# A change to a kernel

A Trainium2 kernel in raw Bass. Each change is traced through the code before it is run; then its result is given, and at the end why.

## The inputs

The reference program's inputs, by name, type and shape:

~~~text
x: float32 [32, 64, 256]
ctx_2048: float32 [32, 64, 256]
g_xattn: float32 [1]
g_ffn: float32 [1]
L0_xattn_Wi: float32 [768, 16]
L0_xattn_bi: float32 [16]
L0_xattn_Wf: float32 [768, 16]
L0_xattn_bf: float32 [16]
L0_xattn_ln_scale: float32 [256]
L0_ffn_gate_w: float32 [60, 256]
L0_ffn_shared_gate_w: float32 [1, 256]
L0_ffn_w13: float32 [60, 352, 256]
L0_ffn_w2: float32 [60, 256, 176]
L0_ffn_se_gate_up_w: float32 [1408, 256]
L0_ffn_se_down_w: float32 [256, 704]
~~~

## The kernel

This version passes the check below. Parts that the changes do not touch are left out, as marked.

~~~python
import concourse.bass as bass
from concourse import mybir
from contextlib import ExitStack
def flamingo_layer(nc, x, ctx, w_i, b_i, w_f, b_f, ln_scale, g_x, g_f,
                   router_w, w13, w2, se_w13, se_w2, consts, out):
    fp32, bf16, i32, u32 = mybir.dt.float32, mybir.dt.bfloat16, mybir.dt.int32, mybir.dt.uint32
    ALU, ACT, AX = mybir.AluOpType, mybir.ActivationFunctionType, mybir.AxisListType
    P = 128
    N, E = x.shape
    S = 64
    T = N // P
    NH = w_i.shape[1]
    DH = E // NH
    KC = E // P
    TG = P // NH
    G = T // TG
# ... lines 17 to 22 stand in the diff
    NE = NR - 1
    K4 = 4
    I2 = w13.shape[1] // KC
    I = I2 // 2
    IH = I // 2
    SUB = se_w13.shape[0] // P
    WB = 4
    NB = (N * K4 - NE) // P + NE
    NB += -NB % WB
    def done(t):
        return t + 1 + DEPTH
    def freed(t):
        return t + 1
    g_dram = nc.dram_tensor("g_dram", (2 * T, NH * S), fp32).ap()
    xT_dram = nc.dram_tensor("xT_dram", (T * P, E), fp32).ap()
    slot_x = nc.dram_tensor("slot_x", (NB * P, E), fp32).ap()
    slot_y = nc.dram_tensor("slot_y", (NB * P, E), fp32).ap()
    with ExitStack() as stack:
        def sb(name, shape, dt=fp32):
            return stack.enter_context(nc.sbuf_tensor(name, shape, dt))
        def sem(name):
            return stack.enter_context(nc.semaphore(name))
        bank = stack.enter_context(nc.psum_tensor("bank", [P, 8, 512], fp32))
        cst = sb("cst", [P, consts.shape[1]])
        at = 0
        ident, at = cst[:, at:at + P], at + P
        tri_seq, at = cst[:, at:at + P], at + P
        tri_all, at = cst[:, at:at + P], at + P
        HC = P // DH
        head_mask, at = cst[:, at:at + HC], at + HC
        neg_mask, at = cst[:, at:at + S], at + S
# ... lines 54 to 59 stand in the diff
        lnsc = sb("lnsc", [P, E])
        gx = sb("gx", [P, 1])
        x_all = sb("x_all", [P, T * E])
        ctx_all = sb("ctx_all", [P, T * E])
        stats = sb("stats", [P, T, 6])
        mv = sb("mv", [P, T * 2])
        rstd = sb("rstd", [P, T])
        gates = sb("gates", [P, T * NG])
        s_all = sb("s_all", [P, T * NH * S])
        qn = [sb(f"qn{p}", [P, E]) for p in range(2)]
        ct = [sb(f"ct{p}", [P, E]) for p in range(2)]
        qkT = [sb(f"qkT{p}", [P, 2 * KC, P]) for p in range(2)]
        qbd = [sb(f"qbd{p}", [P, KC, HC, P]) for p in range(2)]
        lf = sb("lf", [P, T * NH])
        fcum = sb("fcum", [P, T * NH])
        a_all = sb("a_all", [P, T * NH])
        m_all = sb("m_all", [P, T * NH])
# ... lines 77 to 90 stand in the diff
        rw = sb("rw", [P, KC, NR])
        gf = sb("gf", [P, 1])
        used = {}
        def within(big, n, rows=P):
            lo = used.get(big.name, 0)
            used[big.name] = lo + n
            assert lo + n <= big.shape[1]
            return big[0:rows, lo:lo + n]
        def old(n):
            return within(s_all, n)
        xn_all = old(T * E)
# ... lines 102 to 111 left out
        sgate = sb("sgate", [P, T])
        cnt = sb("cnt", [P, NE])
        cmp = within(gb[0], NE * T).rearrange("p (n t) -> p n t", t=T)
        nblk = sb("nblk", [P, NE])
        EP = 32
        ecum = [sb(f"ecum{p}", [P, EP + NE]) for p in range(2)]
        slotf = sb("slotf", [P, T, K4])
# ... lines 119 to 126 stand in the diff
        xT = [within(hq, E).rearrange("p (c s) -> p c s", s=P) for _ in range(2)]
        sg = [within(dd[1], I) for _ in range(2)]
        hb = [within(dd[1], I) for _ in range(2)]
# ... lines 130 to 137 stand in the diff
        qn_ready, tr_done, qkT_ready, qbd_ready = sem("qn_ready"), sem("tr_done"), sem("qkT_ready"), sem("qbd_ready")
        gates_done, scores_done = sem("gates_done"), sem("scores_done")
        gates_out, scores_out = sem("gates_out"), sem("scores_out")
        steps = {}
        def after(eng, step_sem, ins):
            steps[step_sem.name] = steps.get(step_sem.name, 0) + 1
            ins.then_inc(step_sem, 1)
            eng.wait_ge(step_sem, steps[step_sem.name])
        def paired(eng, step, first=0, last=T):
            with eng.Fori(first // 2, last // 2) as it:
                for p in range(2):
                    step(it * 2 + p, p)
        with nc.Block() as block:
            @block.sync
            def _(sp):
                sp.dma_start(cst[:, :], consts).then_inc(s_c, 16)
                xr = x.rearrange("(t p) e -> p t e", p=P)
                cr = ctx.rearrange("(t p) e -> p t e", p=P)
                for h in range(4):
                    r = slice(h * T // 4, (h + 1) * T // 4)
                    c = slice(h * T * E // 4, (h + 1) * T * E // 4)
                    sp.dma_start(x_all[:, c].rearrange("p (t e) -> p t e", e=E), xr[:, r, :]).then_inc(s_x, 16)
                for h in range(4):
                    r = slice(h * T // 4, (h + 1) * T // 4)
                    c = slice(h * T * E // 4, (h + 1) * T * E // 4)
                    sp.dma_start(ctx_all[:, c].rearrange("p (t e) -> p t e", e=E), cr[:, r, :]).then_inc(s_w, 16)
                def load_ctx(t, p):
                    sp.wait_ge(tr_done, freed(t))
                    sp.dma_start(ct[p][:, :], ctx[bass.ds(t * P, P), :]).then_inc(ctx_in[p], 16)
                paired(sp, load_ctx)
            @block.gpsimd
# ... lines 169 to 176 stand in the diff
            def _(dve):
                dve.sem_inc(qn_ready, DEPTH)
                dve.sem_inc(qbd_ready, DEPTH)
                dve.wait_ge(s_w, 16 * 10)
                nc.vector.tensor_tensor(wctx[:, :, :], wi_sb[:, KC:2 * KC, :], wi_sb[:, 2 * KC:3 * KC, :], ALU.add).then_inc(wctx_ready, 1)
                dve.wait_ge(s_x, 64)
                for t in range(T):
                    ins = nc.vector.bn_stats(out=stats[:, t, :], in_=x_all[:, t * E:(t + 1) * E])
                after(dve, dve_step, ins)
# ... lines 186 to 189 left out
                nc.vector.tensor_scalar(rstd[:, :], var, 1.0e-5, None, ALU.add).then_inc(rstd_in, 1)
                dve.wait_ge(rstd_sq, 1)
                after(dve, dve_step, nc.vector.reciprocal(rstd[:, :], rstd[:, :]))
                def norm(t, p):
                    dve.wait_ge(tr_done, freed(t))
                    nc.vector.tensor_scalar(qn[p][:, :], x_all[:, bass.ds(t * E, E)], mv[:, bass.ds(t * 2, 1)],
                                            rstd[:, bass.ds(t, 1)], ALU.subtract, ALU.mult).then_inc(qn_ready, 1)
                def spread(t, p):
                    dve.wait_ge(qkT_ready, done(t))
                    dve.wait_ge(scores_done, freed(t))
                    nc.vector.tensor_tensor(qbd[p][:, :, :, :],
                                            qkT[p][:, 0:KC, :].unsqueeze(2).to_broadcast([P, KC, HC, P]),
                                            head_mask.unsqueeze(1).unsqueeze(3).to_broadcast([P, KC, HC, P]),
                                            ALU.mult).then_inc(qbd_ready, 1)
                def step(t, p):
                    norm(t + 1, 1 - p)
                    spread(t, p)
                dve.wait_ge(s_c, 16)
# ... lines 208 to 210 left out
                spread(T - 1, 1)
            @block.scalar
            def _(act):
                act.sem_inc(qkT_ready, DEPTH)
                act.sem_inc(gates_out, DEPTH)
                act.sem_inc(scores_out, DEPTH)
                act.dma_start(wi_sb[:, :, 0:NH], w_i.rearrange("(c p) h -> p c h", p=P)).then_inc(s_w, 16)
                act.dma_start(wi_sb[:, :, NH:NG], w_f.rearrange("(c p) h -> p c h", p=P)).then_inc(s_w, 16)
                act.dma_start(bias_bc[:, 0:NH], b_i.partition_broadcast(P)).then_inc(s_w, 16)
# ... lines 220 to 233 stand in the diff
                    act.wait_ge(tr_done, done(t))
                    act.wait_ge(scores_done, freed(t))
                    nc.scalar.activation(qkT[p][:, :, :], bank[:, 4 + p, :].rearrange("p (c s) -> p c s", s=P),
                                         ACT.Copy).then_inc(qkT_ready, 1)
                def copy_out(t, p):
                    act.wait_ge(gates_done, done(t))
                    nc.scalar.activation(gates[:, bass.ds(t * NG, NG)], bank[:, 6 + p, 0:NG], ACT.Copy).then_inc(gates_out, 1)
                    act.wait_ge(scores_done, done(t))
                    dst = s_all[:, bass.ds(t * NH * S, NH * S)].rearrange("p (c m) -> p c m", c=KC)
                    nc.scalar.activation(dst, bank[:, 2 * p:2 * p + 2, :], ACT.Copy).then_inc(scores_out, 1)
                def step(t, p):
                    copy_qkT(t + 1, 1 - p)
                    copy_out(t, p)
# ... lines 247 to 297 left out
        with nc.Block() as block:
            @block.vector
            def _(dve):
# ... lines 301 to 312 left out
                while sh < S:
                    to = scan[1 - k][:, :, PAD:PAD + S] if 2 * sh < S else gcum[:, :, :]
                    ins = nc.vector.tensor_tensor(to, scan[k][:, :, PAD:PAD + S],
# ... lines 316 to 323 left out
            def _(act):
                act.wait_ge(z_ready, 1)
                after(act, act_step, nc.scalar.activation(sc, sc, ACT.Exp))
                nc.scalar.activation(sc, sc, ACT.Ln, bias=1.0).then_inc(l_ready, 1)
                act.wait_ge(m_ready, 1)
                nc.scalar.activation(m_all[:, :], m_all[:, :], ACT.Exp, scale=-1.0).then_inc(em_ready, 1)
                nc.scalar.activation(gx[:, :], gx[:, :], ACT.Tanh)
            @block.tensor
            def _(pe):
                pe.wait_ge(lf_ready, 1)
                nc.tensor.matmul(bank[:, 0, 0:T * NH], tri_seq, lf[:, :], start=True, stop=True).then_inc(f_done, 1)
# ... lines 335 to 343 left out
            def _(sp):
                sp.wait_ge(g_ready, 1)
                gd = g_dram.rearrange("(g t b) (h s) -> g b t h s", g=G, b=2, s=S)
                for g in range(G):
                    for b in range(2):
                        for t in range(TG):
                            sp.dma_start(gd[g, b, t, :, :], gcum[t * NH:(t + 1) * NH, 2 * g + b, :]).then_inc(g_out, 16)
                sp.wait_ge(g_out, 16 * 2 * T)
# ... lines 352 to 475 stand in the diff
        with nc.Block() as block:
            @block.vector
            def _(dve):
                dve.sem_inc(xn_ready, DEPTH)
                for t in range(T):
                    ins = nc.vector.bn_stats(out=stats[:, t, :], in_=x_all[:, t * E:(t + 1) * E])
                after(dve, dve_step, ins)
                for t in range(T):
                    ins = nc.vector.bn_aggr(out=mv[:, 2 * t:2 * t + 2], in_=stats[:, t, :])
                after(dve, dve_step, ins)
                var = mv[:, :].rearrange("p (t c) -> p t c", c=2)[:, :, 1]
                nc.vector.tensor_scalar(rstd[:, :], var, 1.0e-5, None, ALU.add).then_inc(r5_in, 1)
# ... lines 488 to 490 left out
                def norm(t, p):
                    dve.wait_ge(xT_done, freed(t))
                    dve.wait_ge(xn_kept, freed(t))
                    nc.vector.tensor_scalar(qn[p][:, :], x_all[:, bass.ds(t * E, E)], mv[:, bass.ds(t * 2, 1)],
                                            rstd[:, bass.ds(t, 1)], ALU.subtract, ALU.mult).then_inc(xn_ready, 1)
                paired(dve, norm)
            @block.gpsimd
            def _(pool):
                pool.sem_inc(xn_kept, DEPTH)
                def keep(t, p):
                    pool.wait_ge(xn_ready, done(t))
                    pool.tensor_copy(xn_all[:, bass.ds(t * E, E)], qn[p][:, :]).then_inc(xn_kept, 1)
                paired(pool, keep)
            @block.scalar
# ... lines 505 to 510 stand in the diff
                    for p in range(2):
                        t = it * 2 + p
                        act.wait_ge(xT_done, done(t))
                        act.wait_ge(lg_done, freed(t))
                        act.wait_ge(xT_st[p], it * 16)
                        nc.scalar.activation(qkT[p][:, 0:KC, :], bank[:, 4 + p, 0:E].rearrange("p (c s) -> p c s", s=P),
                                             ACT.Copy).then_inc(xT_copied, 1)
                        act.wait_ge(lg_done, done(t))
                        nc.scalar.activation(lg_all[:, bass.ds(t * NR, NR)], bank[:, 6 + p, 0:NR], ACT.Copy).then_inc(lg_out, 1)
            @block.sync
            def _(sp):
                with sp.Fori(0, T // 2) as it:
                    for p in range(2):
                        t = it * 2 + p
                        sp.wait_ge(xT_copied, done(t))
                        sp.dma_start(xT_dram[bass.ds(t * P, P), :], qkT[p][:, 0:KC, :].rearrange("p c s -> p (c s)")).then_inc(xT_st[p], 16)
            @block.tensor
# ... lines 528 to 534 stand in the diff
                    for c in range(KC):
                        ins = nc.tensor.transpose(bank[:, 4 + p, c * P:(c + 1) * P], qn[p][:, c * P:(c + 1) * P], ident)
                    ins.then_inc(xT_done, 1)
                def logits(t, p):
                    pe.wait_ge(xT_copied, done(t))
                    pe.wait_ge(lg_out, freed(t))
                    for c in range(KC):
                        ins = nc.tensor.matmul(bank[:, 6 + p, 0:NR], qkT[p][:, c, :], rw[:, c, :], start=(c == 0), stop=(c == KC - 1))
                    ins.then_inc(lg_done, 1)
                def step(t, p):
                    transposes(t + 1, 1 - p)
                    logits(t, p)
# ... lines 547 to 555 left out
        with nc.Block() as block:
            @block.vector
            def _(dve):
# ... lines 559 to 570 left out
                for k in range(K4):
                    ins = nc.vector.tensor_tensor(tn(oh[k]), iota_e.unsqueeze(1).to_broadcast([P, T, NE]),
# ... lines 573 to 614 left out
                for b in range(2):
                    r = slice(b * HB * NE, (b + 1) * HB * NE)
                    ins = nc.vector.tensor_tensor(pos[:, r], pos[:, r], bank[:, b, 0:HB * NE], ALU.add)
# ... lines 618 to 625 left out
            def _(act):
                act.wait_ge(e_in, 1)
                nc.scalar.activation(prob, prob, ACT.Exp)
                nc.scalar.activation(wk[:, :], wk[:, :], ACT.Exp)
                nc.scalar.activation(sgate[:, :], sgate[:, :], ACT.Exp, scale=-1.0)
                nc.scalar.activation(gf[:, :], gf[:, :], ACT.Tanh).then_inc(e_out, 1)
            @block.tensor
            def _(pe):
                pe.wait_ge(oh_ready, 1)
                for b in range(2):
                    for k, lhs in enumerate((tri_b, ones_b)):
                        for q in range(K4):
                            ins = nc.tensor.matmul(bank[:, 2 * k + b, 0:HB * NE], lhs[:, :], oh[q][:, b * HB * NE:(b + 1) * HB * NE],
                                                   start=(q == 0), stop=(q == K4 - 1))
                ins.then_inc(rank_done, 1)
                pe.wait_ge(eob_ready, 1)
                nc.tensor.matmul(bank[0:1, 4, 0:P], eob[:, 0:1], ident, start=True, stop=True).then_inc(eobT_done, 1)
        scattered = sem("scattered")
        xs_in = [sem(f"xs_in{p}") for p in range(2)]
        sgu_done, ssg_ready, sh_ready, shT_done, shT_ready, sy_done, sy_out = (
            sem(n) for n in ("sgu_done", "ssg_ready", "sh_ready", "shT_done", "shT_ready", "sy_done", "sy_out"))
# ... lines 647 to 651 left out
        def turn(p):
            for c in range(2):
                ins = nc.tensor.transpose(bank[0:IH, 4 + p, c * P:(c + 1) * P], hb[p][:, c * IH:(c + 1) * IH], ident)
            return ins
        def down(p, ybank, w, at_w, first, last):
            for c in range(2):
                ins = nc.tensor.matmul(bank[:, ybank, 0:E], hT[p][:, c, :], w[:, at_w + c * E:at_w + (c + 1) * E],
                                       start=(first and c == 0), stop=(last and c == 1))
            return ins
        NS = SUB * T
# ... lines 662 to 668 stand in the diff
                        c = t * K4 + k
                        pool.indirect_dma_start(slot_x[:, :], bass.IndirectOffsetOnAxis(slotu[:, c:c + 1], 0),
                                                xn_all[:, t * E:(t + 1) * E], None).then_inc(scattered, 16)
                pool.wait_ge(scattered, 16 * T * K4)
            @block.sync
            def _(sp):
                def load(t, p):
                    sp.dma_start(xT[p][:, :, :].rearrange("p c s -> p (c s)"), xT_dram[bass.ds(t * P, P), :]).then_inc(xs_in[p], 16)
                load(0, 0)
                load(1, 1)
                with sp.Fori(1, T // 2) as it:
                    for p in range(2):
                        sp.wait_ge(sgu_done, (it - 1) * (2 * SUB) + p * SUB + SUB + DEPTH)
                        load(it * 2 + p, p)
            @block.tensor
            def _(pe):
# ... lines 685 to 690 stand in the diff
                    pe.wait_ge(sh_ready, freed(s))
                    up(s, j % 2, xT[j // SUB], se13[:, j % SUB, :], 0).then_inc(sgu_done, 1)
                def pe_turn(s, j):
                    pe.wait_ge(sh_ready, done(s))
                    pe.wait_ge(shT_ready, freed(s))
                    turn(j % 2).then_inc(shT_done, 1)
                def pe_down(s, t, j):
                    if j % SUB == 0:
                        pe.wait_ge(sy_out, freed(t))
                    pe.wait_ge(shT_ready, done(s))
# ... lines 701 to 703 left out
                def body(it, lag):
                    for j in range(R):
                        s = it * R + j
                        pe_up(s, j, it + 1)
                        if lag or j >= 1:
                            pe_turn(s - 1, (j - 1) % R)
                        if lag or j >= 2:
                            t2 = it * 2 + (j - 2) // SUB if j >= 2 else it * 2 - 1
                            pe_down(s - 2, t2, (j - 2) % R)
# ... lines 713 to 731 left out
                def step(s, p):
                    silu(s + 1, 1 - p)
                    copy_hT(s, p)
# ... lines 735 to 739 left out
            def _(dve):
# ... lines 741 to 746 left out
                def keep(t, p):
                    dve.wait_ge(sy_done, done(t * SUB + SUB - 1))
                    xs = x_all[:, bass.ds(t * E, E)]
# ... lines 750 to 767 left out
        with nc.Block() as block:
# ... lines 769 to 803 left out
            def _(pe):
# ... lines 805 to 828 left out
                def body(it, lag, lead=True):
                    for b in range(WB):
                        i = it * WB + b
                        if lead or b < WB - 1:
                            rows(i + 1, (b + 1) % WB, it + 1 if b < WB - 1 else it + 2)
                        pe_up(i, b, it + 1)
                        if lag or b >= 1:
                            pe_turn(i - 1, (b - 1) % WB)
                        if lag or b >= 2:
                            pe_down(i - 2, (b - 2) % WB, it + 1 if b >= 2 else it)
# ... lines 839 to 847 left out
            def _(act):
# ... lines 849 to 865 left out
                def body(it, lag, again):
                    for b in range(WB):
                        i = it * WB + b
                        silu(i, b)
                        if lag or b >= 1:
                            copy_hT(i - 1, (b - 1) % WB)
                        if lag or b >= 2:
                            rounds = (it if b >= 2 else it - 1) if again or b >= 2 and lag else None
                            copy_y(i - 2, (b - 2) % WB, rounds)
# ... lines 875 to 882 left out
            def _(dve):
                dve.sem_inc(bx_ready, DEPTH)
                dve.sem_inc(bh_ready, DEPTH)
                def copy_x(i, b):
                    dve.wait_ge(bx_done, done(i))
                    dve.wait_ge(bgu_done, freed(i))
                    nc.vector.tensor_copy(xT[b % 2][:, :, :], bank[:, 2 + b % 2, 0:E].rearrange("p (c s) -> p c s", s=P)).then_inc(bx_ready, 1)
                def mul(i, b):
                    dve.wait_ge(bsg_ready, done(i))
                    dve.wait_ge(bhT_done, freed(i))
                    nc.vector.tensor_tensor(hb[b % 2][:, :], sg[b % 2][:, :], bank[:, b % 2, I:I2], ALU.mult).then_inc(bh_ready, 1)
                def step(i, p):
                    copy_x(i + 1, 1 - p)
                    mul(i, p)
                copy_x(0, 0)
                paired(dve, step, 0, NB - 2)
# ... lines 899 to 905 stand in the diff
            @block.gpsimd
            def _(pool):
                for c in range(T * K4):
                    if c >= YB:
                        pool.wait_ge(added, c - YB + 1)
                    pool.indirect_dma_start(yg[c % YB], None, slot_y[:, :],
                                            bass.IndirectOffsetOnAxis(slotu[:, c:c + 1], 0)).then_inc(yg_in[c % YB], 16)
            @block.vector
            def _(dve):
                for c in range(T * K4):
                    t = c // K4
                    dve.wait_ge(yg_in[c % YB], 16 * (c // YB + 1))
                    if c:
                        dve.wait_ge(added, c)
                    xs = x_all[:, t * E:(t + 1) * E]
                    nc.vector.scalar_tensor_tensor(xs, yg[c % YB], wk[:, c:c + 1], xs, ALU.mult, ALU.add).then_inc(added, 1)
            @block.sync
            def _(sp):
                for t in range(T):
                    sp.wait_ge(added, K4 * (t + 1))
                    sp.dma_start(out[t * P:(t + 1) * P, :], x_all[:, t * E:(t + 1) * E]).then_inc(s_out, 16)
                sp.wait_ge(s_out, 16 * T)
def kernel(x, ctx_2048, g_xattn, g_ffn, L0_xattn_Wi, L0_xattn_bi, L0_xattn_Wf, L0_xattn_bf, L0_xattn_ln_scale,
# ... lines 929 to 932 left out
    P, S, DH = 128, 64, 16
    row, col = np.arange(P)[:, None], np.arange(P)[None, :]
    same = row // S == col // S
    consts = np.concatenate([
        row == col,
        (row <= col) & same,
        row < col,
        (row // DH == np.arange(P // DH)[None, :]) * DH ** -0.5,
        np.where(row % S > np.arange(S)[None, :], -1.0e30, 0.0),
# ... lines 942 to 947 stand in the diff
    def width_first(w):
        e, n, k = w.shape
        return swapped(w).reshape(e, k // P, P, n).transpose(0, 2, 1, 3).reshape(e * P, -1)
    def inner_first(w):
        e, k, n = w.shape
        return swapped(w).reshape(e, 2, n // 2, k).transpose(0, 2, 1, 3).reshape(e * n // 2, -1)
    I = L0_ffn_w2.shape[2]
# ... lines 955 to 974 left out
~~~

## The check

Each version is built for the chip and then run in the instruction-level simulator with its race detector on. The run must end, and the outputs must be finite and agree with the reference within bounds. A version can fail by a data race, a semaphore race, a deadlock, NaN or inf, wrong values, a read of memory that it has not written, or a refusal by the build. The simulator fills memory that was never written with NaN and refuses most reads of bytes that still belong to an earlier tile.

## Change 1, to the kernel above

~~~diff
--- before.py
+++ after.py
@@ -17,6 +17,7 @@
     NG = 2 * NH
     VW = DH + 1
     PAD = S // 2
+    CT = 4
     DEPTH = 2
     NEG = -3.0e38
     NR = router_w.shape[1]
@@ -54,6 +55,7 @@
         iota_e, at = cst[:, at:at + NE], at + NE
         iota_p, at = cst[:, at:at + 1], at + 1
         fills, at = cst[:, at:at + T], at + T
+        seq_mask, at = cst[:, at:at + 2], at + 2
         wi_sb = sb("wi_sb", [P, 3 * KC, NG])
         wctx = sb("wctx", [P, KC, NG])
         bias_bc = sb("bias_bc", [P, NG])
@@ -77,14 +79,15 @@
         scan = [sb(f"scan{p}", [P, 2 * G, PAD + S]) for p in range(2)]
         gcum = sb("gcum", [P, 2 * G, S])
         gb = [sb(f"gb{p}", [P, NH * S]) for p in range(2)]
-        dd = [sb(f"dd{p}", [P, NH * S]) for p in range(2)]
-        vt = [sb(f"vt{p}", [P, NH, VW]) for p in range(2)]
+        dd = [sb(f"dd{b}", [P, NH * S]) for b in range(4)]
+        vbd = [sb(f"vbd{p}", [P, NH // 2, 2, 2, VW]) for p in range(2)]
+        half = sb("half", [P, CT * NH])
         h_all = sb("h_all", [P, T * NH * VW])
-        CT = 4
         hh = sb("hh", [P, CT * NH * DH])
         hq = sb("hq", [P, CT * NH * DH])
         hs = sb("hs", [P, 2, CT * NH])
-        ZW = NB * E // 31
+        NZ = 31
+        ZW = NB * E // NZ
         zeros = sb("zeros", [P, ZW])
         ones_b = sb("ones_b", [P, P], bf16)
         tri_b = sb("tri_b", [P, P], bf16)
@@ -119,8 +122,8 @@
         slotu = sb("slotu", [P, T * K4], u32)
         eob = sb("eob", [P, 1])
         eob_row = sb("eob_row", [1, P], i32)
-        se13 = sb("se13", [P, SUB, KC * I2])
-        se2 = sb("se2", [IH, SUB, 2 * E])
+        se13 = old(SUB * KC * I2).rearrange("p (j n) -> p j n", j=SUB)
+        se2 = within(s_all, SUB * 2 * E, IH).rearrange("p (j n) -> p j n", j=SUB)
         wa = [within(ctx_all, KC * I2) for _ in range(WB)]
         wb = [within(h_all, 2 * E, IH) for _ in range(WB)]
         xg = [within(h_all, E) for _ in range(WB)]
@@ -130,8 +133,9 @@
         hT = [within(hh, 2 * P, IH).rearrange("p (c s) -> p c s", s=P) for _ in range(2)]
         yb = [within(h_all, E) for _ in range(WB)]
         s_x, s_w, s_c = sem("s_x"), sem("s_w"), sem("s_c")
+        pool_norm, dve_norm, dve_sum = sem("pool_norm"), sem("dve_norm"), sem("dve_sum")
         pool_step, dve_step, act_step, pe_step = sem("pool_step"), sem("dve_step"), sem("act_step"), sem("pe_step")
-        zeros_ready, cleared, s_se = sem("zeros_ready"), sem("cleared"), sem("s_se")
+        zeros_ready, cleared, s_se, s_r = sem("zeros_ready"), sem("cleared"), sem("s_se"), sem("s_r")
         ctx_in = [sem(f"ctx_in{p}") for p in range(2)]
         rstd_in, rstd_sq = sem("rstd_in"), sem("rstd_sq")
         wctx_ready = sem("wctx_ready")
@@ -169,8 +173,11 @@
             def _(pool):
                 pool.memset(zeros[:, :], 0.0).then_inc(zeros_ready, 1)
                 pool.memset(ones_b[:, :], 1.0)
-                pool.memset(vt[0][:, :, DH:VW], 1.0)
-                pool.memset(vt[1][:, :, DH:VW], 1.0)
+                pool.memset(half[:, :], -0.5)
+                pool.wait_ge(s_c, 16)
+                for p in range(2):
+                    for b in range(2):
+                        pool.tensor_copy(vbd[p][:, :, b, :, DH], seq_mask[:, b:b + 1].unsqueeze(2).to_broadcast([P, NH // 2, 2]))
                 pool.memset(scan[0][:, :, 0:PAD], NEG)
                 pool.memset(scan[1][:, :, 0:PAD], NEG)
             @block.vector
@@ -220,14 +227,8 @@
                 act.dma_start(bias_bc[:, NH:NG], b_f.partition_broadcast(P)).then_inc(s_w, 16)
                 act.dma_start(lnsc[:, :], ln_scale.partition_broadcast(P)).then_inc(s_w, 16)
                 act.dma_start(gx[:, :], g_x.partition_broadcast(P)).then_inc(s_w, 16)
-                act.dma_start(gf[:, :], g_f.partition_broadcast(P)).then_inc(s_se, 16)
-                act.dma_start(rw[:, :, :], router_w.rearrange("(c p) n -> p c n", p=P)).then_inc(s_se, 16)
-                act.dma_start(se13[:, :, :], se_w13.rearrange("(j p) n -> p j n", p=P)).then_inc(s_se, 16)
-                act.dma_start(se2[:, :, :], se_w2.rearrange("(j p) n -> p j n", p=IH)).then_inc(s_se, 16)
-                act.wait_ge(zeros_ready, 1)
-                clear = slot_x.rearrange("(p n) e -> p (n e)", p=P)
-                for z in range(31):
-                    act.dma_start(clear[:, z * ZW:(z + 1) * ZW], zeros[:, :]).then_inc(cleared, 16)
+                act.dma_start(gf[:, :], g_f.partition_broadcast(P)).then_inc(s_r, 16)
+                act.dma_start(rw[:, :, :], router_w.rearrange("(c p) n -> p c n", p=P)).then_inc(s_r, 16)
                 act.wait_ge(rstd_in, 1)
                 nc.scalar.activation(rstd[:, :], rstd[:, :], ACT.Sqrt).then_inc(rstd_sq, 1)
                 def copy_qkT(t, p):
@@ -352,124 +353,168 @@
         gb_in = [sem(f"gb_in{p}") for p in range(2)]
         d_ready, dm_ready, e_ready, c_ready, vt_ready, h_done, h_out = (
             sem(n) for n in ("d_ready", "dm_ready", "e_ready", "c_ready", "vt_ready", "h_done", "h_out"))
-        hd = [dd[0], dd[1]]
+        hc_ready, sq_ready, var_ready, rs_ready, hn_ready, x_ready = (
+            sem(n) for n in ("hc_ready", "sq_ready", "var_ready", "rs_ready", "hn_ready", "x_ready"))
+        lnsc_ready = sem("lnsc_ready")
+        NCH = CT * NH
+        NQ = T // CT
+        DB = len(dd)
+        hh3 = hh[:, :].rearrange("p (h d) -> p h d", d=DH)
+        hq3 = hq[:, :].rearrange("p (h d) -> p h d", d=DH)
+        r0, r1 = hs[:, 0, :], hs[:, 1, :]
         def hs3(v):
             return v.rearrange("p (h s) -> p h s", s=S)
         with nc.Block() as block:
             @block.sync
             def _(sp):
+                clear = slot_x.rearrange("(p n) e -> p (n e)", p=P)
                 def load_g(t, p):
                     sp.wait_ge(d_ready, freed(t))
                     for b in range(2):
                         sp.dma_start(gb[p][b * S:(b + 1) * S, :], g_dram[bass.ds(t * 2 + b, 1), :].to_broadcast([S, NH * S])).then_inc(gb_in[p], 16)
-                paired(sp, load_g)
+                with sp.Fori(0, T // 2) as it:
+                    for p in range(2):
+                        load_g(it * 2 + p, p)
+                        sp.dma_start(clear[:, bass.ds((it * 2 + p) * ZW, ZW)], zeros[:, :]).then_inc(cleared, 16)
+                for z in range(T, NZ):
+                    sp.dma_start(clear[:, z * ZW:(z + 1) * ZW], zeros[:, :]).then_inc(cleared, 16)
             @block.gpsimd
             def _(pool):
                 pool.sem_inc(d_ready, DEPTH)
                 pool.sem_inc(vt_ready, DEPTH)
-                with pool.Fori(0, T // 2) as it:
-                    for p in range(2):
-                        t = it * 2 + p
-                        pool.wait_ge(gb_in[p], it * 32 + 32)
-                        pool.wait_ge(h_done, freed(t))
-                        pool.tensor_tensor(hs3(hd[p][:, :]), a_all[:, bass.ds(t * NH, NH)].unsqueeze(2).to_broadcast([P, NH, S]),
-                                           hs3(gb[p][:, :]), ALU.subtract).then_inc(d_ready, 1)
-                        pool.tensor_copy(vt[p][:, :, 0:DH], ctx_all[:, bass.ds(t * E, E)].rearrange("p (h d) -> p h d", d=DH)).then_inc(vt_ready, 1)
+                def spread(t, p, d, rounds, first):
+                    pool.wait_ge(gb_in[p], rounds * 32)
+                    if not first:
+                        pool.wait_ge(h_done, t - DB + 1 + DEPTH)
+                    pool.tensor_tensor(hs3(dd[d][:, :]), a_all[:, bass.ds(t * NH, NH)].unsqueeze(2).to_broadcast([P, NH, S]),
+                                       hs3(gb[p][:, :]), ALU.subtract).then_inc(d_ready, 1)
+                    pool.wait_ge(h_done, freed(t))
+                    for b in range(2):
+                        ins = pool.tensor_tensor(vbd[p][:, :, b, :, 0:DH],
+                                                 ctx_all[:, bass.ds(t * E, E)].rearrange("p (j h d) -> p j h d", h=2, d=DH),
+                                                 seq_mask[:, b:b + 1].unsqueeze(2).unsqueeze(3).to_broadcast([P, NH // 2, 2, DH]), ALU.mult)
+                    ins.then_inc(vt_ready, 1)
+                def root(c):
+                    pool.wait_ge(var_ready, c + 1)
+                    pool.tensor_tensor(r1, r1, half[:, :], ALU.pow).then_inc(rs_ready, 1)
+                def residual(c):
+                    pool.wait_ge(hn_ready, c + 1)
+                    pool.tensor_tensor(hh[:, :].rearrange("p (t e) -> p t e", e=E), hh[:, :].rearrange("p (t e) -> p t e", e=E),
+                                       lnsc[:, :].unsqueeze(1).to_broadcast([P, CT, E]), ALU.mult).then_inc(pool_norm, 1)
+                    pool.wait_ge(pool_norm, c + 1)
+                    xs = x_all[:, bass.ds(c * (CT * E), CT * E)]
+                    pool.tensor_tensor(xs, xs, hh[:, :], ALU.add).then_inc(x_ready, 1)
+                def body(it, norm):
+                    for u in range(CT):
+                        spread(it * CT + u, u % 2, u, it * 2 + u // 2 + 1, not norm)
+                        if norm and u == 2:
+                            root(it - 1)
+                        if norm and u == 3:
+                            residual(it - 1)
+                body(0, False)
+                pool.wait_ge(lnsc_ready, 1)
+                with pool.Fori(1, NQ) as it:
+                    body(it, True)
+                root(NQ - 1)
+                residual(NQ - 1)
             @block.vector
             def _(dve):
                 dve.sem_inc(dm_ready, DEPTH)
                 dve.sem_inc(c_ready, DEPTH)
-                def clip(t, p):
+                nc.vector.tensor_scalar(lnsc[:, :], lnsc[:, :], gx[:, 0:1], None, ALU.mult).then_inc(lnsc_ready, 1)
+                def clip(t, d):
                     dve.wait_ge(d_ready, done(t))
-                    nc.vector.scalar_tensor_tensor(hs3(hd[p][:, :]), hs3(hd[p][:, :]), 0.0,
+                    nc.vector.scalar_tensor_tensor(hs3(dd[d][:, :]), hs3(dd[d][:, :]), 0.0,
                                                    neg_mask.unsqueeze(1).to_broadcast([P, NH, S]), ALU.min, ALU.add).then_inc(dm_ready, 1)
-                def weigh(t, p):
+                def weigh(t, d):
                     dve.wait_ge(e_ready, done(t))
-                    nc.vector.tensor_tensor(hd[p][:, :], hd[p][:, :], s_all[:, bass.ds(t * NH * S, NH * S)], ALU.mult).then_inc(c_ready, 1)
-                def step(t, p):
-                    clip(t + 1, 1 - p)
-                    weigh(t, p)
+                    nc.vector.tensor_tensor(dd[d][:, :], dd[d][:, :], s_all[:, bass.ds(t * NH * S, NH * S)], ALU.mult).then_inc(c_ready, 1)
+                PER = 6
+                def norm(c, part, n=[0]):
+                    def link(ins):
+                        n[0] += 1
+                        ins.then_inc(dve_norm, 1)
+                        dve.wait_ge(dve_norm, c * PER + n[0])
+                    if part == 0:
+                        n[0] = 0
+                        h4 = h_all[:, bass.ds(c * (NCH * VW), NCH * VW)].rearrange("p (h d) -> p h d", d=VW)
+                        dve.wait_ge(h_out, c * CT + CT + DEPTH)
+                        link(nc.vector.scalar_tensor_tensor(r0, h4[:, :, DH], -1.0, h4[:, :, DH], ALU.mult, ALU.max))
+                        link(nc.vector.tensor_tensor(r0, r0, m_all[:, bass.ds(c * NCH, NCH)], ALU.max))
+                        link(nc.vector.tensor_scalar(r0, r0, 1.0e-6, None, ALU.add))
+                        link(nc.vector.reciprocal(r0, r0))
+                        dve.wait_ge(x_ready, c)
+                        link(nc.vector.tensor_tensor(hh3, h4[:, :, 0:DH], r0.unsqueeze(2).to_broadcast([P, NCH, DH]), ALU.mult))
+                        link(nc.vector.tensor_reduce(r1, hh3, AX.X, ALU.add))
+                        nc.vector.scalar_tensor_tensor(hh3, r1.unsqueeze(2).to_broadcast([P, NCH, DH]), -1.0 / DH, hh3, ALU.mult, ALU.add).then_inc(hc_ready, 1)
+                        assert n[0] == PER
+                    if part == 1:
+                        dve.wait_ge(sq_ready, c + 1)
+                        nc.vector.tensor_reduce(r1, hq3, AX.X, ALU.add).then_inc(dve_sum, 1)
+                        dve.wait_ge(dve_sum, c + 1)
+                        nc.vector.tensor_scalar(r1, r1, 1.0 / DH, 1.0e-6, ALU.mult, ALU.add).then_inc(var_ready, 1)
+                    if part == 2:
+                        dve.wait_ge(rs_ready, c + 1)
+                        nc.vector.tensor_tensor(hh3, hh3, r1.unsqueeze(2).to_broadcast([P, NCH, DH]), ALU.mult).then_inc(hn_ready, 1)
+                def body(it, first, last):
+                    for u in range(CT):
+                        if not (last and u == CT - 1):
+                            clip(it * CT + u + 1, (u + 1) % CT)
+                        if not first:
+                            norm(it - 1, u)
+                        weigh(it * CT + u, u)
                 clip(0, 0)
-                paired(dve, step, 0, T - 2)
-                step(T - 2, 0)
-                weigh(T - 1, 1)
+                body(0, True, False)
+                with dve.Fori(1, NQ - 1) as it:
+                    body(it, False, False)
+                body(NQ - 1, False, True)
+                for part in range(3):
+                    norm(NQ - 1, part)
             @block.scalar
             def _(act):
                 act.sem_inc(e_ready, DEPTH)
                 act.sem_inc(h_out, DEPTH)
-                def expo(t, p):
+                def expo(t, d):
                     act.wait_ge(dm_ready, done(t))
-                    nc.scalar.activation(hd[p][:, :], hd[p][:, :], ACT.Exp).then_inc(e_ready, 1)
+                    nc.scalar.activation(dd[d][:, :], dd[d][:, :], ACT.Exp).then_inc(e_ready, 1)
                 def copy_h(t, p):
                     act.wait_ge(h_done, done(t))
                     for b in range(2):
-                        ins = nc.scalar.activation(h_all[b * S:(b + 1) * S, bass.ds(t * NH * VW, NH * VW)],
-                                                   bank[b * S:(b + 1) * S, 2 * p + b, 0:NH * VW], ACT.Copy)
+                        dst = h_all[b * S:(b + 1) * S, bass.ds(t * NH * VW, NH * VW)].rearrange("p (k j h d) -> p k j h d", k=2, h=2, d=VW)
+                        for h in range(2):
+                            src = bank[h * S:(h + 1) * S, 2 * p:2 * p + 2, 0:NH * VW].rearrange("p k (j b h d) -> p k j b h d", b=2, h=2, d=VW)
+                            ins = nc.scalar.activation(dst[:, :, :, h, :], src[:, :, :, b, h, :], ACT.Copy)
                     ins.then_inc(h_out, 1)
-                def step(t, p):
-                    expo(t + 1, 1 - p)
-                    copy_h(t, p)
+                def square(c):
+                    act.wait_ge(hc_ready, c + 1)
+                    nc.scalar.activation(hq[:, :], hh[:, :], ACT.Square).then_inc(sq_ready, 1)
+                def body(it, first, last):
+                    for u in range(CT):
+                        if not (last and u == CT - 1):
+                            expo(it * CT + u + 1, (u + 1) % CT)
+                        if not first and u == 1:
+                            square(it - 1)
+                        copy_h(it * CT + u, u % 2)
                 expo(0, 0)
-                paired(act, step, 0, T - 2)
-                step(T - 2, 0)
-                copy_h(T - 1, 1)
+                body(0, True, False)
+                with act.Fori(1, NQ - 1) as it:
+                    body(it, False, False)
+                body(NQ - 1, False, True)
+                square(NQ - 1)
             @block.tensor
             def _(pe):
                 pe.sem_inc(h_done, DEPTH)
-                def product(t, p):
-                    pe.wait_ge(c_ready, done(t))
-                    pe.wait_ge(vt_ready, done(t))
-                    pe.wait_ge(h_out, freed(t))
-                    pe.sem_inc(pe_step, 1)
-                    for h in range(NH):
-                        for b in range(2):
-                            r = slice(b * S, (b + 1) * S)
-                            ins = nc.tensor.matmul(bank[r, 2 * p + b, h * VW:(h + 1) * VW], hd[p][r, h * S:(h + 1) * S],
-                                                   vt[p][r, h, :], start=True, stop=True)
-                    ins.then_inc(h_done, 1)
-                paired(pe, product)
-        var_ready, var_sq = sem("var_ready"), sem("var_sq")
-        with nc.Block() as block:
-            @block.vector
-            def _(dve):
-                after(dve, dve_step, nc.vector.tensor_scalar(lnsc[:, :], lnsc[:, :], gx[:, 0:1], None, ALU.mult))
-                base = steps[dve_step.name]
-                NCH = CT * NH
-                PER = 13
-                with dve.Fori(0, T // CT) as q:
-                    n = [0]
-                    def link(ins):
-                        n[0] += 1
-                        ins.then_inc(dve_step, 1)
-                        dve.wait_ge(dve_step, q * PER + base + n[0])
-                    h4 = h_all[:, bass.ds(q * (NCH * VW), NCH * VW)].rearrange("p (h d) -> p h d", d=VW)
-                    r0, r1 = hs[:, 0, :], hs[:, 1, :]
-                    hh3 = hh[:, :].rearrange("p (h d) -> p h d", d=DH)
-                    hq3 = hq[:, :].rearrange("p (h d) -> p h d", d=DH)
-                    link(nc.vector.scalar_tensor_tensor(r0, h4[:, :, DH], -1.0, h4[:, :, DH], ALU.mult, ALU.max))
-                    link(nc.vector.tensor_tensor(r0, r0, m_all[:, bass.ds(q * NCH, NCH)], ALU.max))
-                    link(nc.vector.tensor_scalar(r0, r0, 1.0e-6, None, ALU.add))
-                    link(nc.vector.reciprocal(r0, r0))
-                    link(nc.vector.tensor_tensor(hh3, h4[:, :, 0:DH], r0.unsqueeze(2).to_broadcast([P, NCH, DH]), ALU.mult))
-                    link(nc.vector.tensor_reduce(r1, hh3, AX.X, ALU.add))
-                    link(nc.vector.scalar_tensor_tensor(hh3, r1.unsqueeze(2).to_broadcast([P, NCH, DH]), -1.0 / DH, hh3, ALU.mult, ALU.add))
-                    link(nc.vector.tensor_tensor(hq[:, :], hh[:, :], hh[:, :], ALU.mult))
-                    link(nc.vector.tensor_reduce(r1, hq3, AX.X, ALU.add))
-                    nc.vector.tensor_scalar(r1, r1, 1.0 / DH, 1.0e-6, ALU.mult, ALU.add).then_inc(var_ready, 1)
-                    dve.wait_ge(var_sq, q + 1)
-                    link(nc.vector.reciprocal(r1, r1))
-                    link(nc.vector.tensor_tensor(hh3, hh3, r1.unsqueeze(2).to_broadcast([P, NCH, DH]), ALU.mult))
-                    xs = x_all[:, bass.ds(q * (CT * E), CT * E)]
-                    link(nc.vector.tensor_tensor(hh[:, :].rearrange("p (t e) -> p t e", e=E), hh[:, :].rearrange("p (t e) -> p t e", e=E),
-                                                 lnsc[:, :].unsqueeze(1).to_broadcast([P, CT, E]), ALU.mult))
-                    link(nc.vector.tensor_tensor(xs, xs, hh[:, :], ALU.add))
-                    assert n[0] == PER
-                steps[dve_step.name] += PER * (T // CT)
-            @block.scalar
-            def _(act):
-                with act.Fori(0, T // CT) as q:
-                    act.wait_ge(var_ready, q + 1)
-                    nc.scalar.activation(hs[:, 1, :], hs[:, 1, :], ACT.Sqrt).then_inc(var_sq, 1)
+                with pe.Fori(0, NQ) as it:
+                    for u in range(CT):
+                        t, p = it * CT + u, u % 2
+                        pe.wait_ge(c_ready, done(t))
+                        pe.wait_ge(vt_ready, done(t))
+                        pe.wait_ge(h_out, freed(t))
+                        for j in range(NH // 2):
+                            at = (j % 4) * 4 * VW
+                            ins = nc.tensor.matmul(bank[:, 2 * p + j // 4, at:at + 4 * VW], dd[u][:, j * P:(j + 1) * P],
+                                                   vbd[p][:, j, :, :, :].rearrange("p b h d -> p (b h d)"), start=True, stop=True)
+                        ins.then_inc(h_done, 1)
         xn_ready, xT_done, xT_copied, lg_done, lg_out, xn_kept, r5_in, r5_sq = (
             sem(n) for n in ("xn_ready", "xT_done", "xT_copied", "lg_done", "lg_out", "xn_kept", "r5_in", "r5_sq"))
         xT_st = [sem(f"xT_st{p}") for p in range(2)]
@@ -505,6 +550,8 @@
             def _(act):
                 act.sem_inc(xT_copied, DEPTH)
                 act.sem_inc(lg_out, DEPTH)
+                act.dma_start(se13[:, :, :], se_w13.rearrange("(j p) n -> p j n", p=P)).then_inc(s_se, 16)
+                act.dma_start(se2[:, :, :], se_w2.rearrange("(j p) n -> p j n", p=IH)).then_inc(s_se, 16)
                 act.wait_ge(r5_in, 1)
                 nc.scalar.activation(rstd[:, :], rstd[:, :], ACT.Sqrt).then_inc(r5_sq, 1)
                 with act.Fori(0, T // 2) as it:
@@ -528,7 +575,7 @@
             def _(pe):
                 pe.sem_inc(xT_done, DEPTH)
                 pe.sem_inc(lg_done, DEPTH)
-                pe.wait_ge(s_se, 64)
+                pe.wait_ge(s_r, 32)
                 def transposes(t, p):
                     pe.wait_ge(xn_ready, done(t))
                     pe.wait_ge(xT_copied, freed(t))
@@ -662,7 +709,7 @@
         with nc.Block() as block:
             @block.gpsimd
             def _(pool):
-                pool.wait_ge(cleared, 16 * 31)
+                pool.wait_ge(cleared, 16 * NZ)
                 pool.wait_ge(slots_ready, 1)
                 for t in range(T):
                     for k in range(K4):
@@ -685,6 +732,7 @@
                 pe.sem_inc(sgu_done, DEPTH)
                 pe.sem_inc(shT_done, DEPTH)
                 pe.sem_inc(sy_done, DEPTH)
+                pe.wait_ge(s_se, 32)
                 def pe_up(s, j, rounds):
                     if j % SUB == 0:
                         pe.wait_ge(xs_in[j // SUB], rounds * 16)
@@ -899,7 +947,7 @@
                 step(NB - 2, 0)
                 mul(NB - 1, 1)
         YB = 8
-        yg = [old(E) for _ in range(YB)]
+        yg = [b[:, i * E:(i + 1) * E] for b in (dd[2], dd[3]) for i in range(4)]
         yg_in = [sem(f"yg_in{b}") for b in range(YB)]
         added, s_out = sem("added"), sem("s_out")
         with nc.Block() as block:
@@ -942,6 +990,7 @@
         np.arange(L0_ffn_w2.shape[0])[None, :] + 0 * row,
         row,
         P * np.arange(x.size // x.shape[-1] // P)[None, :] + 0 * row,
+        row // S == np.arange(P // S)[None, :],
     ], axis=1).astype(np.float32)
     def swapped(a):
         return np.ascontiguousarray(np.swapaxes(a, -1, -2))
~~~

### Trace

1. The hunks in order.
   - `CT = 4` moves up, and `seq_mask` takes two more columns of `cst`.
   - `dd` grows to four buffers. `vbd` replaces `vt`, `half` is new, and `NZ = 31` is named.
   - `se13` and `se2` move into `s_all`.
   - Among the new semaphores are `pool_norm`, `dve_norm`, `dve_sum` and `s_r`.
   - The Pool preamble fills `half` and the mask columns of `vbd`.
   - The Activation queue loses the `se13`/`se2` loads and the clears.
   - The two blocks (gate product, head norm) become one, across five engines.
   - `se13`/`se2` load in the router block, and PE waits there on `s_r`.
   - The scatter waits `16 * NZ`, and PE waits `s_se` 32 in the shared-expert block.
   - `yg` moves to `dd[2]`, `dd[3]`, and `consts` gains the sequence mask.

2. Sizes. `dst` splits by `c=KC` against two banks, so KC=2, E=256, and with DH=16, NH=16. The host constants agree with S=64. The name `ctx_2048` suggests N=2048, T=16; then NQ=4. `ZW` must come out whole: NB=124 gives 124*256/31 = 1024. The clear view holds 124*256 = 31744 = 31*1024 columns: 16 slices in the loop, 15 after. `cleared` ends at 16*31, the value waited on.

3. Constants order. `cst` is cut `iota_e`, `iota_p`, `fills`, `seq_mask`; the host appends arange, `row`, `P * arange`, then `row // S == arange(2)`. These agree. Pool reads `seq_mask` in the first block after `pool.wait_ge(s_c, 16)`, and `s_c` has one DMA. Written before read.

4. Space. `dd` adds 8 KiB and `vbd` about 2 KiB, while `se13` and `se2` leave as tensors of their own; growth is small or negative. Inside `s_all` there are T*NH*S = 16384 columns, of which `xn_all` takes 4096. `yg` gives back 2048. What lines 102 to 111 take from `s_all` is left out, so the `within` assertion cannot be summed; nothing printed shows it exceeded.

5. Is the product still right? `vbd[p][:, j, b, h, 0:DH]` holds ctx of head 2j+h, times the mask of sequence b. The matmul takes `dd[u][:, j*P:(j+1)*P]`, two heads of 64 columns, so output row h'*64+s and column (b,h,d) sum only over partitions of sequence b. The wanted cells have h'=h. `copy_h` reads rows `h * S`, cell `[:, :, :, b, h, :]`, shape [64,2,4,17], and writes rows `b * S` at `dst[:, :, :, h, :]`, with head k*8+2j+h. Matmul j lands in bank 2p+j//4 at 68*(j%4), so k=j//4. Four 68s make 272 = NH*VW, inside a 512-column bank. Column DH receives the mask, hence the sum of weights per sequence, as the ones did before. Correct.

6. PSUM flags. Every matmul has `start=True`; the Trainium skill's PSUM page says this clears bits over the bank and not data. Nothing accumulates, so neighbouring results stay. PE writes 2p, 2p+1 after `h_out` reaches freed(t)=t+1, which is 2+(t-1): copy t-2 finished. ACT reads only the pair whose `h_done` has come. No bank meets two engines.

7. `dd` reuse. Slot u=t%4. Spread t waits `t - DB + 1 + DEPTH` = t-1. PE's count after product t-4 is 2+t-3 = t-1. For t=4 that is 3, one product. For t=0..3 `first` is true and no earlier user exists. `vbd[p]` waits t+1, product t-2. `gb_in[p]` at t=5: it=1, u=1, rounds=3, 96; loads 1, 3, 5 on p=1 give 96. The next load on that semaphore needs `d_ready` of 5, issued after this wait, so no later increment fills it.

8. Deadlock through the in-order queues, at it=1. DVE runs clip(5), norm part 0, weigh(4). Part 0 wants `h_out` >= 6, copy_h(3). ACT does expo(4) first, whose clip(4) DVE issued at u=3 of it=0. product(3) needs weigh(3), done, and vt 3, whose `h_done` wait is product 1. clip(5) needs spread(5), behind spread(4)'s wait for product(2). All are earlier work.
   - Part 1 wants `square(0)`, behind expo(5), copy_h(4), expo(6). copy_h(4) needs weigh(4), which precedes part 1; clip(6) comes before part 1 at u=1.
   - clip(7) at u=2 needs spread(7), behind `root(0)`, which needs part 1 at u=1. Spread(6)'s `vbd` half needs product(4), whose weigh was at u=0.
   - clip(8) at u=3 needs spread(8), behind `residual(0)`, which needs part 2 at u=2, and behind vt 7, which needs product 5, whose weigh was at u=1.
   No cycle. In the last body clip(16) is skipped, then parts 0 to 2 of c=3 meet `square(3)`, `root(3)`, `residual(3)`.

9. Norm counts. Links: max, max, add, reciprocal, multiply, reduce, six = PER; the closing subtract increments `hc_ready`. Values run c*6+1 to c*6+6, for c=0,1,2,3 contiguous. `n` is reset in part 0. Every dependent DVE pair has a wait; in part 1 `dve_sum` stands between the reduce and the scale.

10. Shared scratch. `hh` at c+1 is rewritten after `x_ready` >= c+1, the residual's last read. `hq` is rewritten by square(c+1) after `hc_ready`, which DVE reaches after its reduce of c fed `var_ready`. `r1` passes DVE, Pool (`var_ready`/`rs_ready`), DVE. Its rewrite by the reduce at c+1 follows `x_ready`, hence `hn_ready`. Is part 2's write of `hh` a race with ACT's square? It follows `rs_ready`, `var_ready`, `sq_ready`. Ordered.

11. Pool operands. All are SBUF; shapes [P,8,2,16] and [P,4,256] match. `half` is [P,64] like `r1`. r1 is mean square plus 1e-6, so the power -0.5 is finite and equals the old square root and reciprocal. The Trainium skill does not say whether Pool takes `ALU.pow`; that stays a small risk. `pool_norm` separates the two residual instructions. `lnsc_ready` precedes `residual`. The old `dve_step` bookkeeping goes out together with its increments, so the later `after` counts match.

12. Moved loads. `se13`, `se2` are written to `s_all` in the router block, after the block whose `weigh` last read the scores. Their columns are disjoint from `xn_all`, since `used` only advances. PE waits 32 = two DMAs before its first `up`. `rw`/`gf` have two DMAs on `s_r`, and PE waits 32 before logits; Tanh of `gf` is a block later. `zeros` was filled in the first block and sync reads it in a later one, so the removed `zeros_ready` wait is covered. The scatter waits for all clears. The last printed use of `dd[2]`, `dd[3]` before `yg` is in the product block, and eight slices of 256 fill them.

13. Nothing found leads to a failure. The riskiest new access is Pool's write of `dd[d]` four products ahead, closed by `pool.wait_ge(h_done, t - DB + 1 + DEPTH)`. Remaining doubt is the unseen `s_all` total and the power operation. The forecast is a pass, with a build refusal as the leading alternative.

Verdict before the run: it passes the check (chance of passing: 85 in 100).

### Result

The version passed the check.

## Why change 1 passed

A near version failed with a semaphore race:

~~~text
SemaphoreRace: PE (I-1484) waits for semaphore $112 s_se >= 32, which can be met by Activation (I-228) (incremented it to 16), Activation (I-229) (incremented it to 32) and also by Activation (I-1394) (incremented it to 48), Activation (I-1395) (incremented it to 64): on hardware the wait may pass after either.
~~~

From that version to this one:

~~~diff
--- before.py
+++ after.py
@@ -136,5 +136,5 @@
         pool_norm, dve_norm, dve_sum = sem("pool_norm"), sem("dve_norm"), sem("dve_sum")
         pool_step, dve_step, act_step, pe_step = sem("pool_step"), sem("dve_step"), sem("act_step"), sem("pe_step")
-        zeros_ready, cleared, s_se = sem("zeros_ready"), sem("cleared"), sem("s_se")
+        zeros_ready, cleared, s_se, s_r = sem("zeros_ready"), sem("cleared"), sem("s_se"), sem("s_r")
         ctx_in = [sem(f"ctx_in{p}") for p in range(2)]
         rstd_in, rstd_sq = sem("rstd_in"), sem("rstd_sq")
@@ -228,6 +228,6 @@
                 act.dma_start(lnsc[:, :], ln_scale.partition_broadcast(P)).then_inc(s_w, 16)
                 act.dma_start(gx[:, :], g_x.partition_broadcast(P)).then_inc(s_w, 16)
-                act.dma_start(gf[:, :], g_f.partition_broadcast(P)).then_inc(s_se, 16)
-                act.dma_start(rw[:, :, :], router_w.rearrange("(c p) n -> p c n", p=P)).then_inc(s_se, 16)
+                act.dma_start(gf[:, :], g_f.partition_broadcast(P)).then_inc(s_r, 16)
+                act.dma_start(rw[:, :, :], router_w.rearrange("(c p) n -> p c n", p=P)).then_inc(s_r, 16)
                 act.wait_ge(rstd_in, 1)
                 nc.scalar.activation(rstd[:, :], rstd[:, :], ACT.Sqrt).then_inc(rstd_sq, 1)
@@ -576,5 +576,5 @@
                 pe.sem_inc(xT_done, DEPTH)
                 pe.sem_inc(lg_done, DEPTH)
-                pe.wait_ge(s_se, 32)
+                pe.wait_ge(s_r, 32)
                 def transposes(t, p):
                     pe.wait_ge(xn_ready, done(t))
@@ -733,5 +733,5 @@
                 pe.sem_inc(shT_done, DEPTH)
                 pe.sem_inc(sy_done, DEPTH)
-                pe.wait_ge(s_se, 64)
+                pe.wait_ge(s_se, 32)
                 def pe_up(s, j, rounds):
                     if j % SUB == 0:
~~~

It holds because each moved load's semaphore counts only the DMAs that its wait is for. `gf` and `rw` are the printed increments of `s_r`, 16 + 16, and PE waits `pe.wait_ge(s_r, 32)` in the router block. `se13` and `se2` give `s_se` 16 + 16, and PE waits `pe.wait_ge(s_se, 32)` in the shared-expert block. Each wait needs the whole total.

The near version kept all four loads on `s_se`, total 64, and waited for 32 in the router block. There Activation also issues the `se13`/`se2` loads, with no printed wait between them and PE's. Activation I-228 and I-229 are likely the `gf`/`rw` loads, I-1394 and I-1395 the later two, and PE I-1484 the router wait. The message says that either pair may meet it, so PE could read `rw` unloaded.

The message gives the rule; the Trainium skill's DMA page supports it: engines finish independently, so a later DMA's increments can fill an earlier one's count on a shared semaphore. The kernel before the change also put four loads on `s_se`, but its only printed wait was 64, the total.

The trace in hindsight. The forecast was right. Step 12 decided it: two DMAs on `s_r` against 32, and two on `s_se` against 32. It counts both totals but does not say that one shared semaphore would fail, and step 13 ranks another access as riskiest. Recounted: spread t waits t - 1, reached after product t - 4; `gb_in` at t=5 is 96; `h_out` for chunk 0 is 6; PER is 6; `cleared` gets 16 + 15 DMAs.

Step 2 took T=16 from the name `ctx_2048` and assumed NB=124; step 4 left the `s_all` sum open, since lines are left out. The pass settles for this build and simulator the two doubts of step 13, the `s_all` total and Pool's `ALU.pow`; a chip run of either is not run.

To carry over. When loads that share a semaphore are moved so that some are issued beside a wait for the others, check that the wait equals the total of all increments that are ordered neither after the wait nor after the increments that it counts; if it is only part of it, the loads need separate semaphores or such an order.
